# A change to a kernel

A Trainium2 kernel in raw Bass. Each change is traced through the code before it is run; then its result is given, and at the end why.

## The inputs

The reference program's inputs, by name, type and shape:

~~~text
L0_attn_x: float32 [8, 1024, 256]
L0_attn_Wq: float32 [256, 256]
L0_attn_bq: float32 [256]
L0_attn_Wk: float32 [256, 256]
L0_attn_bk: float32 [256]
L0_attn_Wv: float32 [256, 256]
L0_attn_bv: float32 [256]
L0_attn_Wp: float32 [256, 256]
L0_attn_bp: float32 [256]
L0_attn_rel_bias_table: float32 [32, 16]
L0_ffn_col_emb: float32 [16, 256]
L0_ffn_gate_w1: float32 [256, 128]
L0_ffn_gate_b1: float32 [128]
L0_ffn_gate_w2: float32 [128, 16]
L0_ffn_gate_b2: float32 [16]
L0_ffn_W_cols: float32 [16, 256, 64]
L0_ffn_b_cols: float32 [16, 64]
L0_ffn_proj_w: float32 [1024, 256]
L0_ffn_proj_b: float32 [256]
L0_ffn_ln_g: float32 [256]
L0_ffn_ln_b: float32 [256]
~~~

## The kernel

This version passes the check below. Parts that the changes do not touch are left out, as marked.

~~~python
from contextlib import ExitStack
import numpy as np
import concourse.bass as bass
from concourse import mybir
from concourse.alu_op_type import AluOpType as ALU
F32 = mybir.dt.float32
BF16 = mybir.dt.bfloat16
ACT = mybir.ActivationFunctionType
AX = mybir.AxisListType
P = 128
B, T, C = 8, 1024, 256
H, D = 16, 16
GH = 4
NG = H // GH
NT = T // P
CT = 2
CH = CT * P
NC = T // CH
KC = C // P
E = 16
N = 64
EM = E * N // P
BUCKETS = 32
LOWEST = -3.0e38
OFF = -1.0e30
STACK = 6 * D
Q_PARTS = (0, 0, 0, 1, 1, 2)
K_PARTS = (0, 1, 2, 0, 1, 0)
LEAD = NG + 1
HALF = 512
EXTRA = E
QKV = 3 * C + EXTRA
STEPS = [
# ... lines 34 to 37 left out
NS = len(STEPS)
SLOTS = NS * GH
BIASED = [0, 1, 2, 6, 7, 8, 9]
LAST_STEP = (2, NS - 1)
RING = 3
PROBS = 4
SETUP = 2
ROW_TILES = [
# ... lines 46 to 53 left out
EARLY, LATE = range(3), range(3, len(ROW_TILES))
ALL_ROWS = [(h, k) for ks in (EARLY, LATE) for h in range(GH) for k in ks]
ROW_AT = {row: at for at, row in enumerate(ALL_ROWS)}
FIRST_LATE = (0, LATE[0])
PV_AFTER = 8
SPREAD = 4
SHEAR = 3 * P
N_OFF = 512
CHOSEN_STEPS = 8
NORM_STEPS = 5
M_PIECE = 2
C_PIECES = CT * EM // M_PIECE
N_PIECES = 2
BESIDE = {1: [('columns', 3)],
# ... lines 68 to 94 left out
OPENING = [("columns", 0), ("columns", 1), ("columns", 2)]
NEURONS = [("neurons", (k, m)) for k in range(EM // N_PIECES) for m in range(N_PIECES)]
FIRST = ["stats", "center", "x_turn", "qk_begun 0", "qk 0", "qk_begun 1", "qk 1", "v 0", "v 1", "hidden", "gate"]
BETWEEN = ["next center", "choose", "next x_turn", "qk_turn 0", "left 0", "middle 0", "later stats", "tie",
           "next qk_begun 0", "next qk 0", "qk_turn 1", "left 1", "choice", "middle 1", "next qk_begun 1", "next qk 1",
           "mask_turn", "next v 0", "next v 1", "next hidden", "next gate"]
FINAL = [stage for stage in BETWEEN if stage.split()[0] not in ("next", "later")]
CLOSING = [("load", None), ("load_v", None), ("neurons", (0, 0)), ("neurons", (0, 1)), ("pv", NS - 1), ("o_out", 1),
# ... lines 103 to 105 left out
FRONT = {"x_turn", "qk_begun", "qk", "v", "hidden", "gate", "choose", "tie", "qk_turn", "left", "middle"}
FRONT_AHEAD = {"stats", "center"}
FRONT_BEHIND = {"choice", "mask_turn"}
FFN = {"ffn_in", "skip", "neurons"}
FFN_LATER = {"columns", "y2_stats", "finish", "rest_in"}
BANKED = {"x_turn", "qk", "v", "gate", "qk_turn", "mask_turn", "o_turn", "shift_turn",
          "columns", "y_turn", "project"}
PE_TIME = {"score": 2, "pv": 9, "columns": 9, "neurons": 10, "x_turn": 4, "qk": 9, "v": 9, "qk_begun": 9,
           "project_begun": 9, "hidden": 9, "qk_turn": 4, "mask_turn": 2, "o_turn": 4, "y_turn": 4,
           "project": 9}
DVE_TIME = {"score": 2, "center": 7, "qk": 6, "v": 5, "gate": 1, "choose": 3, "tie": 4, "choice": 3,
# ... lines 117 to 119 left out
    for at, (stage, arg) in enumerate(plan):
# ... lines 121 to 125 left out
    for at, p in enumerate(plan):
# ... lines 127 to 137 left out
NEEDS = {"qk_begun": "x_turn", "qk": "x_turn", "v": "x_turn", "hidden": "x_turn",
# ... lines 139 to 141 left out
    def __init__(self):
        self.stages, self.banks, self.rings, self.used = [], 0, 0, {}
    def add(self, stage, g, arg=None):
        needs = self.used.get(NEEDS.get(stage))
        if stage in ("left", "middle"):
# ... lines 147 to 178 left out
        def here(stage):
            return (has_front if stage in FRONT
                    else batch + (g + LEAD + 1) // NC < B if stage in FRONT_AHEAD
                    else batch + (g + LEAD - 1) // NC < B if stage in FRONT_BEHIND else has_ffn if stage in FFN else has_later if stage in FFN_LATER
                    else has_next if stage in ("widen", "shift", "shift_turn")
                    else has_load if stage in ("load_q", "load_k", "load", "load_v")
                    else (g == NG - 1 or (g == 0 and batch > 0)) if stage in ("y_turn", "project_begun", "project")
                    else True)
# ... lines 187 to 189 left out
        for stage, arg in plan:
# ... lines 191 to 199 left out
    def add(stage, g):
        stage, *arg = stage.removeprefix("next ").removeprefix("later ").split()
        o.add(stage, g, int(arg[0]) if arg else None)
    def between(g, beside):
        for stage in BETWEEN:
            at = g + {"next": 1, "later": 2}.get(stage.split()[0], 0)
            if at < 0:
                add(stage, at)
            for stage, at, arg in beside.get(stage, []):
                o.add(stage, at, arg)
    for stage in FIRST:
# ... lines 211 to 226 left out
    for stage, arg in [("columns", k) for k in range(C_PIECES)]:
        o.add(stage, -1, arg)
    done = early
    for at, (stage, arg) in enumerate(plan):
        o.add(stage, 0 if stage in FRONT_AHEAD else -1, arg)
# ... lines 232 to 238 left out
def layer_kernel(nc, a, out):
    ctx = ExitStack()
    with ctx:
        def sb(name, shape, dt=F32):
            return ctx.enter_context(nc.sbuf_tensor(name, shape, dt))
        def pb(name, shape, dt=F32):
            return ctx.enter_context(nc.psum_tensor(name, shape, dt))
        def sem(name):
            return ctx.enter_context(nc.semaphore(name))
        kept_d = nc.dram_tensor("kept_d", (B, NC, P, 2, CT * C), F32, kind="Internal").ap()
        parts_d = nc.dram_tensor("parts_d", (B, 3, 2 * KC, P, T), BF16, kind="Internal").ap()
        v_d = nc.dram_tensor("v_d", (B, P, NT, C), F32, kind="Internal").ap()
        rest_d = nc.dram_tensor("rest_d", (B, P, NT, C), F32, kind="Internal").ap()
        offsets_d = nc.dram_tensor("offsets_d", (2, H, N_OFF), F32, kind="Internal").ap()
        sheared_d = nc.dram_tensor("sheared_d", (2, H, P, SHEAR), F32, kind="Internal").ap()
        ident = sb("ident", [P, P])
        ident_b = sb("ident_b", [P, P], BF16)
# ... lines 256 to 261 left out
        b_qkv = sb("b_qkv", [P, 3 * C])
        b_gate = sb("b_gate", [P, E])
        b_hid = sb("b_hid", [P, 1])
        b_cols = sb("b_cols", [P, EM])
        b_proj = sb("b_proj", [P, C])
        gain = sb("gain", [P, C])
        b_rest = sb("b_rest", [P, C])
        rank = sb("rank", [P, E])
        power = sb("power", [P, CT])
        rotary = sb("rotary", [P, NT, 3, D // 2])
        pick = sb("pick", [E, EM * P], BF16)
# ... lines 273 to 283 left out
        skip = again[:, 0, :].rearrange("p (t f) -> p t f", f=C)
        ffn_t = again[:, 1, :].rearrange("p (k n) -> p k n", n=CH)
        def normed(g):
            return (skip, ffn_t) if g == -LEAD else (xn, xn_t)
        rest = sb("rest", [P, CT, C])
        qk = sb("qk", [P, CT, 2 * C])
        rot = sb("rot", [P, CT, 2 * C])
# ... lines 291 to 308 left out
        act_t = sb("act_t", [P, EM, CH])
        y2 = sb("y2", [P, CT, C])
# ... lines 311 to 315 left out
        stack_k = [sb(f"stack_k{i}", [STACK + 3, GH, T], BF16) for i in range(2)]
        v_in = sb("v_in", [P, NT, GH * D])
        v_aug = [sb(f"v_aug{i}", [P, NT, GH, 32]) for i in range(2)]
# ... lines 319 to 327 left out
        y_t = sb("y_t", [P, KC, CH])
        result = sb("result", [P, 2, CT, C])
        ring = [pb(f"scores{i}", [P, HALF]) for i in range(RING)]
        row_ring = [pb(f"rows{i}", [P, 512]) for i in range(2)]
        o_bank = pb("o_bank", [P, HALF])
        bank_pair = [pb(f"bank{i}", [P, 512]) for i in range(2)]
        weights_in = sem("weights_in")
        columns_in = sem("columns_in")
        filled = sem("filled")
        embedded = sem("embedded")
        rest_bias = sem("rest_bias")
        cast = sem("cast")
        offsets_made = sem("offsets_made")
        offsets_out = sem("offsets_out")
        sheared = sem("sheared")
# ... lines 343 to 393 left out
        result_out = [sem(f"result_out{i}") for i in range(2)]
        parts_of_run = [prologue(), iteration(0), iteration(1), iteration(B - 2), iteration(B - 1)]
        LOOPS = B - 3
        assert parts_of_run[2].banks % 2 == 0 and parts_of_run[2].rings % RING == 0
        def run(engine, body):
            banks, rings = 0, 0
            for order, b in zip(parts_of_run, (-1, 0, None, B - 2, B - 1)):
                if b is None:
                    with engine.Fori(1, 1 + LOOPS) as b:
                        half = order.banks // 2
                        body(order.stages, b, (b * half + (banks // 2 - half + SETUP), banks % 2),
                             (b * order.rings + (rings - order.rings), rings % RING))
                    banks += LOOPS * order.banks
                    rings += LOOPS * order.rings
                else:
                    body(order.stages, b, (banks // 2 + SETUP, banks % 2), (rings, rings % RING))
                    banks += order.banks
                    rings += order.rings
        def bank_use(bank_n, use):
            return (use + bank_n[1]) % 2, bank_n[0] + (use + bank_n[1]) // 2
        def projected(b, g):
            return b if g == NG - 1 else b - 1
        def chunk_of(b, g):
            n = g + LEAD
            if isinstance(b, int) and b < 0:
                return n // NC, n % NC, n
            fb, c = b + n // NC, n % NC
            return fb, c, fb * NC + c
        def ffn_of(b, g, ahead):
            m = g + ahead
            if isinstance(b, int) and b < 0:
                return m // NC, m % NC, m
            fb, c = b + m // NC, m % NC
            return fb, c, fb * NC + c
        def next_group(b, g):
            ab, ag = (0, 0) if g < 0 else (b, g + 1) if g + 1 < NG else (b + 1, 0)
            return ab, ag, ab * NG + ag
        def loaded_group(b, g):
            tb, tg = (0, g + 2) if g < 0 else (b, g + 2) if g + 2 < NG else (b + 1, g + 2 - NG)
            return tb, tg, tb * NG + tg
        def wait(eng, s, value):
            if not isinstance(value, int) or value > 0:
                eng.wait_ge(s, value)
        def alone(eng):
            eng.sem_inc(counted, 1)
        block = ctx.enter_context(nc.Block())
        @block.sync
        def _(sp):
            def every(ap1d, n):
                return bass.AP(ap1d.tensor, 0, [[0, P], [1, n]])
            x_v = a["x"].rearrange("b (c t p) f -> b c p t f", c=NC, p=P)
            out_v = out.rearrange("b (c t p) f -> b c p t f", c=NC, p=P)
            def load_x(fb, c):
                wait(sp, xn_ready, fb * NC + c - 1)
                alone(sp)
                sp.dma_start(x[:, c % 2], x_v[fb, c]).then_inc(x_in[c % 2], 16)
            first_in = [
                (ident[:, :], a["ident"]), (rank[:, :], every(a["rank"], E)),
                (rotary[:, :, :, :], a["rotary"]),
                (w_qkv[:, :, 0:C], a["Wq"].rearrange("(k p) n -> p k n", p=P)),
                (w_qkv[:, :, C:2 * C], a["Wk"].rearrange("(k p) n -> p k n", p=P)),
                (w_qkv[:, :, 2 * C:3 * C], a["Wv"].rearrange("(k p) n -> p k n", p=P)),
                (b_qkv[:, 0:C], every(a["bq"], C)), (b_qkv[:, C:2 * C], every(a["bk"], C)),
                (b_qkv[:, 2 * C:3 * C], every(a["bv"], C)),
                (w_hid[:, :, :], a["gate_w1"].rearrange("(k p) n -> p k n", p=P)),
                (b_hid[:, :], a["gate_b1"].rearrange("(p o) -> p o", o=1)),
                (w_gate[:, :], a["gate_w2"]), (b_gate[:, :], every(a["gate_b2"], E)),
                (b_proj[:, :], every(a["proj_b"], C)), (gain[:, :], every(a["ln_g"], C)),
                (b_rest[:, :], every(a["bp"], C)), (skip[:, 0, :], every(a["ln_b"], C)),
                (act_t[0:E, 0, :], a["col_emb"]),
                (act_t[0:E, 1:5, :].rearrange("p m n -> p (m n)"), a["pick"]),
                (y2[0:BUCKETS, 0, 0:H], a["rel_bias_table"]),
                (qk[0:BUCKETS + 1, :, :], a["offset_picks"])]
            assert len(first_in) == LOADS
            with nc.allow_non_contiguous_dma(reason="one bias per partition, once"):
                for dst, src in first_in:
                    sp.dma_start(dst, src).then_inc(weights_in, 16)
                load_x(0, 0)
                load_x(0, 1)
                sp.dma_start(w_out[:, :, :], a["Wp"].rearrange("(k p) n -> p k n", p=P)).then_inc(columns_in, 16)
                sp.dma_start(w_proj[:, :, :], a["proj_w"].rearrange("(m p) n -> p m n", p=P)) \
                    .then_inc(columns_in, 16)
                for k in range(KC):
                    sp.dma_start(w_cols[:, k, :].rearrange("p (c n) -> p c n", n=N),
                                 a["W_cols"][:, k * P:(k + 1) * P, :].rearrange("c p n -> p c n")) \
                        .then_inc(columns_in, 16)
                sp.dma_start(b_cols[:, :], bass.AP(a["b_cols"].tensor, 0, [[1, P], [P, EM]])) \
                    .then_inc(columns_in, 16)
            sp.sem_inc(result_out[0], 16)
            sp.sem_inc(result_out[1], 16)
            sp.wait_ge(offsets_made, 2)
            sp.dma_start(offsets_d.rearrange("r h n -> h r n"), rot[0:H, :, :]).then_inc(offsets_out, 16)
            sp.wait_ge(offsets_out, 16)
            for r in range(2):
                sp.dma_start(sheared_d[r], bass.AP(offsets_d.tensor, r * (H * N_OFF + P),
                                                   [[N_OFF, H], [0, P], [1, SHEAR]])).then_inc(sheared, 16)
            def load_near():
                sp.wait_ge(sheared, 32)
                for r, near in enumerate((near_cols, near_rows)):
                    sp.dma_start(near[:, :, :], bass.AP(sheared_d.tensor, r * H * P * SHEAR + P - r,
                                                        [[SHEAR - 1, P], [P * SHEAR, H], [1, 2 * P]])) \
                        .then_inc(near_in, 16)
            def load_half(tb, tg, part, of, at, stack, landed):
                lanes = slice((tg % 2) * GH * D, (tg % 2 + 1) * GH * D)
                times = slice(part * HALF, (part + 1) * HALF)
                for r in range(2 * 3):
                    src = parts_d[tb, of[r], at + tg // 2, lanes, times].rearrange("(d h) t -> d h t", d=D)
                    sp.dma_start(stack[tg % 2][r * D:(r + 1) * D, :, times], src).then_inc(landed[tg % 2], 16)
            def body(stages, b, bank_n, ring_n):
                for stage, g, arg, banks, rings, needs in stages:
# ... lines 504 to 533 left out
                    elif stage == "load_v":
                        tb, tg, ti = loaded_group(b, g)
                        sp.wait_ge(v_out, (tb + 1) * (NC * 16))
                        alone(sp)
                        wait(sp, v_aug_ready, ti)
                        alone(sp)
                        sp.dma_start(v_in[:, :, :], v_d[tb, :, :, tg * GH * D:(tg + 1) * GH * D]) \
# ... lines 541 to 545 left out
                    elif stage == "x_turn":
# ... lines 547 to 549 left out
                            sp.dma_start(kept_d[fb, c], kept[:, :, :]).then_inc(kept_out, 16)
                        if not isinstance(n, int) or n + 2 < B * NC:
                            load_x(*((fb, c + 2) if c + 2 < NC else (fb + 1, c + 2 - NC)))
                    elif stage == "middle" and arg == 1:
                        for i, ready in enumerate((hi_ready, mid_ready, lo_ready)):
                            sp.wait_ge(ready, n * CT + CT)
                            alone(sp)
# ... lines 557 to 560 left out
                    elif stage == "ffn_in":
                        mb, mc, m = ffn_of(b, g, 2)
                        sp.wait_ge(kept_out, m * 16)
                        alone(sp)
                        wait(sp, moments2_ready, m)
                        alone(sp)
                        sp.dma_start(again[:, :, :], kept_d[mb, mc]).then_inc(kept_in, 16)
                    elif stage == "rest_in":
                        mb, mc, m = ffn_of(b, g, 1)
                        wait(sp, rest_out, m * 16)
                        alone(sp)
                        sp.dma_start(rest[:, :, :], x_v[mb, mc]).then_inc(x_again, 16)
# ... lines 573 to 582 left out
                    elif stage == "y_turn" and arg == 0:
                        sp.wait_ge(rest_out, (b + 1) * (NC * 16))
                        for k in range(2):
                            sp.wait_ge(result_out[k], b * (NC // 2 * 16) + 16)
                            alone(sp)
                            sp.dma_start(result[:, k], rest_d[b, :, k * CT:(k + 1) * CT, :]) \
                                .then_inc(rest_in_done[k], 16)
                    elif stage == "project":
                        pb = projected(b, g)
                        sp.wait_ge(bank_drained[i], use + 2)
                        alone(sp)
                        sp.dma_start(out_v[pb, arg], result[:, arg % 2]).then_inc(result_out[arg % 2], 16)
                        k = arg + 1
                        if 2 <= k < NC:
                            sp.wait_ge(result_out[k % 2], pb * (NC // 2 * 16) + (k // 2 + 1) * 16)
                            alone(sp)
                            sp.dma_start(result[:, k % 2], rest_d[pb, :, k * CT:(k + 1) * CT, :]) \
                                .then_inc(rest_in_done[k % 2], 16)
            run(sp, body)
            for i in range(2):
                sp.wait_ge(result_out[i], 16 + B * NC // 2 * 16)
                sp.wait_ge(parts_out[i], B * NC * 16)
            sp.wait_ge(parts_out[2], B * NC * 16)
# ... lines 606 to 609 left out
        def _(pool):
            fills = [(power[:, :], -0.5), (maxima[:, :, :], LOWEST),
                     (y2[BUCKETS:BUCKETS + 1, 0, 0:H], LOWEST)]
            for i in range(2):
                fills += [(v_aug[i][:, :, :, :], 0.0), (v_aug[i][:, :, :, D:D + 1], 1.0),
                          (stack_k[i][STACK:STACK + 3], 1.0)]
            assert len(fills) == FILLS
            for k, (dst, value) in enumerate(fills):
                wait(pool, filled, k)
                pool.memset(dst, value).then_inc(filled, 1)
            pool.wait_ge(embedded, 1)
            pool.tensor_scalar(norm[0:E, 1, 0:1], norm[0:E, 0, 0:1], 1e-24, None, ALU.max).then_inc(embedded, 1)
            pool.wait_ge(embedded, 2)
            pool.tensor_tensor(norm[0:E, 2, 0:1], norm[0:E, 1, 0:1], power[0:E, 0:1], ALU.pow) \
                .then_inc(embedded, 1)
            pool.wait_ge(weights_in, LOADS * 16)
            pool.tensor_tensor(b_rest[:, :], b_rest[:, :], skip[:, 0, :], ALU.add).then_inc(rest_bias, 1)
            pool.wait_ge(rest_bias, 1)
            pool.wait_ge(embedded, 4)
            def body(stages, b, bank_n, ring_n):
                for stage, g, arg, banks, rings, needs in stages:
# ... lines 631 to 635 left out
                    if stage == "stats":
                        wait(pool, rstd_ready, n)
                        pool.wait_ge(moments_ready, n + 1)
                        alone(pool)
# ... lines 640 to 654 left out
                    elif stage == "x_turn":
# ... lines 656 to 666 left out
                        alone(pool)
                        wait(pool, chosen, n * CHOSEN_STEPS - (CHOSEN_STEPS - 1))
                        pool.tensor_tensor(norm[:, 4, :], norm[:, 3, :], power[:, :], ALU.pow) \
                            .then_inc(norm_step, 1)
                    elif stage == "skip":
                        mb, mc, m = ffn_of(b, g, 2)
                        wait(pool, kept_in, m * 16)
                        for t in range(CT):
                            ins = pool.tensor_tensor(skip[:, t, :], skip[:, t, :], b_proj[:, :], ALU.add)
                        ins.then_inc(skip_ready, 1)
                    elif stage == "qk":
                        t = arg
                        q4 = qk[:, t, :].rearrange("p (h s e) -> p h s e", s=2, e=D // 2)
                        q5 = qk[:, t, :].rearrange("p (g h s e) -> p g h s e", h=GH, s=2, e=D // 2)
                        r5 = rot[:, t, :].rearrange("p (g s e h) -> p g h s e", h=GH, s=2, e=D // 2)
                        def turned(k):
                            return rotary[:, c * CT + t, k, :].rearrange("p (g h e) -> p g h e", g=1, h=1) \
                                .to_broadcast((P, 2 * NG, GH, D // 2))
                        pool.wait_ge(bank_drained[i], use + 2)
                        wait(pool, hi_ready, n * CT + (t + 1 - CT))
                        pool.tensor_tensor(r5[:, :, :, 0, :], q5[:, :, :, 1, :], turned(2), ALU.mult)
                        pool.tensor_tensor(r5[:, :, :, 1, :], q5[:, :, :, 0, :], turned(1), ALU.mult) \
                            .then_inc(rope_step, 1)
                        pool.wait_ge(rope_step, n * (2 * CT) + (2 * t + 1))
                        pool.tensor_tensor(q4, q4, rotary[:, c * CT + t, 0, :].rearrange("p (h s e) -> p h s e", h=1, s=1)
                                           .to_broadcast((P, 2 * H, 2, D // 2)), ALU.mult).then_inc(rope_step, 1)
                        pool.wait_ge(rope_step, n * (2 * CT) + (2 * t + 2))
# ... lines 694 to 702 left out
                    elif stage == "middle":
                        t = arg
                        pool.wait_ge(mid_ready, n * CT + (t + 1))
                        wait(pool, parts_out[2], n * 16)
                        pool.tensor_tensor(parts[2][:, :, t * P:(t + 1) * P], left[:, :, :],
                                           parts[1][:, :, t * P:(t + 1) * P], ALU.subtract).then_inc(lo_ready, 1)
                    elif stage == "widen":
                        pool.wait_ge(v_in_done, gi * 16 + 16)
                        wait(pool, probs_used, (gi - 1) * NS + PROBS)
                        alone(pool)
                        pool.tensor_copy(v_aug[ag % 2][:, :, :, 0:D],
                                         v_in[:, :, :].rearrange("p t (h d) -> p t h d", d=D)) \
                            .then_inc(v_aug_ready, 1)
                    elif stage == "y2_stats":
                        mb, mc, m = ffn_of(b, g, 1)
                        wait(pool, rstd2_ready, m)
                        pool.wait_ge(moments2_ready, m + 1)
                        alone(pool)
# ... lines 721 to 727 left out
        def _(act):
            act.sem_inc(bank_drained[0], 1)
            act.sem_inc(bank_drained[1], 1)
            act.sem_inc(ring_drained, RING)
            act.sem_inc(o_out, 1)
            act.wait_ge(weights_in, LOADS * 16)
            act.activation(ident_b[:, :], ident[:, :], ACT.Copy).then_inc(cast, 1)
            act.activation(pick[:, :], act_t[0:E, 1:5, :].rearrange("p m n -> p (m n)"), ACT.Copy) \
                .then_inc(cast, 1)
            for r in range(2):
                act.wait_ge(bank_filled[r], 1)
                act.activation(rot[0:H, r, :], bank_pair[r][0:H, :], ACT.Copy).then_inc(offsets_made, 1)
                act.wait_ge(offsets_made, r + 1)
                act.sem_inc(bank_drained[r], 1)
            act.wait_ge(bank_filled[0], 2)
            act.activation(w_qkv[:, :, 3 * C:QKV], bank_pair[0][:, 0:KC * E].rearrange("p (k e) -> p k e", e=E),
                           ACT.Copy).then_inc(cast, 1)
            act.wait_ge(cast, 3)
            act.sem_inc(bank_drained[0], 1)
            act.sem_inc(bank_drained[1], 1)
            act.wait_ge(offsets_out, 16)
            def body(stages, b, bank_n, ring_n):
                for stage, g, arg, banks, rings, needs in stages:
                    fb, c, n = chunk_of(b, g)
# ... lines 752 to 755 left out
                    if stage == "score":
                        s, h = arg
                        if s in BIASED:
                            act.wait_ge(ring_biased, b * (NG * GH * len(BIASED))
                                        + (g * GH * len(BIASED) + BIASED.index(s) * GH + h + 1))
                        else:
# ... lines 762 to 768 left out
                    elif stage == "o_out":
                        k = b * (2 * NG) + (2 * g + arg)
                        act.wait_ge(probs_used, b * (NG * NS) + (g * NS + LAST_STEP[arg] + 1 + PROBS))
                        act.wait_ge(inv_ready, k + 1)
                        act.activation(o_sb[:, :], o_bank[:, :], ACT.Copy).then_inc(o_out, 1)
                    elif stage == "x_turn":
                        act.wait_ge(bank_filled[i], use + 1)
                        wait(act, kept_out, (n - 1) * 16)
                        for t in range(CT):
                            ins = act.activation(normed(g)[1][:, :, t * P:(t + 1) * P],
                                                 bank[:, t * C:(t + 1) * C].rearrange("p (k n) -> p k n", n=P),
                                                 ACT.Copy)
                        ins.then_inc(bank_drained[i], 1)
                    elif stage == "hidden":
                        act.wait_ge(ring_filled, tile_n + 1)
                        act.activation(hid_t[:, :], ring[(rings + ring_n[1]) % RING][:, 0:CH], ACT.Gelu,
                                       bias=b_hid[:, 0:1]).then_inc(ring_drained, 1)
                    elif stage == "gate":
                        act.wait_ge(bank_drained[i], use + 2)
# ... lines 788 to 792 left out
                    elif stage == "qk_turn":
                        t = arg
                        act.wait_ge(bank_filled[i], use + 1)
                        wait(act, parts_out[0], n * 16)
                        act.activation(parts[0][:, :, t * P:(t + 1) * P],
                                       bank[:, :].rearrange("p (q n) -> p q n", n=P), ACT.Copy) \
                            .then_inc(hi_ready, 1)
                    elif stage == "middle":
                        t = arg
                        j, turned = bank_use(bank_n, needs)
                        act.wait_ge(bank_drained[j], turned + 2)
                        wait(act, parts_out[1], n * 16)
                        act.activation(parts[1][:, :, t * P:(t + 1) * P], left[:, :, :], ACT.Copy) \
                            .then_inc(mid_ready, 1)
                    elif stage == "mask_turn":
                        act.wait_ge(bank_filled[i], use + 1)
                        act.activation(others_t[:, c, :], bank[0:E, 0:CH], ACT.Copy).then_inc(bank_drained[i], 1)
                    elif stage == "shift_turn":
                        act.wait_ge(bank_filled[i], use + 1)
                        wait(act, shift_in, gi * 48)
                        act.activation(shift_t[:, :], bank[:, :].bitcast(BF16)[0:3 * GH * NT, 0:P], ACT.Copy) \
                            .then_inc(bank_drained[i], 1)
                    elif stage == "neurons" and arg[1] == N_PIECES - 1:
                        if g == -2 and arg[0] == 0:
                            act.wait_ge(columns_in, LATE_LOADS * 16)
                        act.wait_ge(ring_filled, tile_n + 1)
                        for m in range(N_PIECES):
# ... lines 820 to 830 left out
            run(act, body)
        @block.tensor
        def _(pe):
            pe.wait_ge(weights_in, LOADS * 16)
            pe.wait_ge(filled, FILLS)
            for r in range(2):
                pe.wait_ge(bank_drained[r], 1)
                pe.matmul(bank_pair[r][0:H, :], y2[0:BUCKETS + 1, 0, 0:H], qk[0:BUCKETS + 1, r, :],
                          start=True, stop=True).then_inc(bank_filled[r], 1)
            pe.wait_ge(bank_drained[0], 2)
# ... lines 841 to 844 left out
            ins.then_inc(bank_filled[0], 1)
            pe.wait_ge(cast, 3)
            pe.nop().then_inc(bank_filled[1], 1)
            pe.sem_inc(probs_used, PROBS)
            def body(stages, b, bank_n, ring_n):
                for stage, g, arg, banks, rings, needs in stages:
# ... lines 851 to 855 left out
                    G = b * NG + g
# ... lines 857 to 888 left out
                    elif stage == "row":
                        h, k = arg
                        i = gi * len(ALL_ROWS) + ROW_AT[arg]
                        loads = ab * (NG // 2) + (ag // 2 + 1)
                        if ROW_AT[arg] == 0:
                            pe.wait_ge(q_early[ag % 2], loads * (6 * 16))
                            pe.wait_ge(k_early[ag % 2], loads * (6 * 16))
                        if arg == FIRST_LATE:
# ... lines 897 to 903 left out
                    elif stage == "x_turn":
                        pe.wait_ge(xn_ready, n + 1)
                        for t in range(CT):
                            for k in range(KC):
                                ins = pe.transpose(bank[:, (t * KC + k) * P:(t * KC + k + 1) * P],
                                                   normed(g)[0][:, t, k * P:(k + 1) * P], ident[:, :])
                        ins.then_inc(bank_filled[i], 1)
                    elif stage in ("qk_begun", "qk", "v"):
                        cols = slice(2 * C, QKV) if stage == "v" else slice(0, 2 * C)
                        for k in {"qk_begun": (0,), "qk": (1,), "v": (0, 1)}[stage]:
                            ins = pe.matmul(bank[:, 0:cols.stop - cols.start],
                                            normed(g)[1][:, k, arg * P:(arg + 1) * P], w_qkv[:, k, cols],
                                            start=(k == 0), stop=(k == KC - 1))
# ... lines 917 to 946 left out
                    elif stage == "neurons":
                        part, m = arg
                        mb, mc, m_at = ffn_of(b, g, 2)
                        if g == -2 and arg == (0, 0):
                            pe.wait_ge(columns_in, LATE_LOADS * 16)
                        if arg == (0, 0):
                            wait(pe, kept_in, m_at * 16)
                        if m == 0:
                            pe.wait_ge(ring_drained, tile_n + 1)
# ... lines 956 to 993 left out
        def _(dve):
            dve.sem_inc(rows_drained, 2)
            dve.sem_inc(inv_ready, 1)
            dve.wait_ge(weights_in, LOADS * 16)
            emb = act_t[0:E, 0, :]
            dve.tensor_tensor_reduce(y2n[0:E, 0, :], emb, emb, 1.0, 0.0, ALU.mult, ALU.add,
                                     norm[0:E, 0, 0:1]).then_inc(embedded, 1)
            dve.wait_ge(embedded, 3)
            dve.tensor_scalar(y2n[0:E, 1, :], emb, norm[0:E, 2, 0:1], None, ALU.mult).then_inc(embedded, 1)
            dve.wait_ge(filled, FILLS)
            dve.wait_ge(bank_filled[0], 2)
            dve.wait_ge(bank_filled[1], 1)
            def each(col):
                return col.rearrange("p (t o) -> p t o", o=1).to_broadcast((P, CT, E))
            def body(stages, b, bank_n, ring_n):
                for stage, g, arg, banks, rings, needs in stages:
# ... lines 1010 to 1028 left out
                    elif stage == "row":
# ... lines 1030 to 1034 left out
                        if ROW_AT[arg] == 0:
                            wait(dve, shift_step, gi * 6)
                            alone(dve)
                        dve.wait_ge(rows_filled, i + 1)
# ... lines 1039 to 1053 left out
                    elif stage == "shift":
                        step = lambda k: dve.wait_ge(shift_step, gi * 6 + k)
                        dve.wait_ge(rows_drained, gi * len(ALL_ROWS) + (len(ALL_ROWS) + 2))
                        dve.tensor_reduce(shift[:, :], maxima[:, :, :].rearrange("p k j -> p j k"), AX.X, ALU.max,
                                          negate=True).then_inc(shift_step, 1)
# ... lines 1059 to 1080 left out
                    elif stage == "stats":
# ... lines 1082 to 1086 left out
                        alone(dve)
                        wait(dve, norm_step, n * NORM_STEPS - 2)
                        alone(dve)
                        for t in range(CT):
                            ins = dve.bn_aggr(moments[:, t, :], stats[:, t, :])
                        ins.then_inc(moments_ready, 1)
                    elif stage == "center":
                        dve.wait_ge(rstd_ready, n + 1)
                        wait(dve, kept_out, (n - 1) * 16)
                        for t in range(CT):
                            ins = dve.tensor_scalar(normed(g)[0][:, t, :], x[:, c % 2, t, :], moments[:, t, 0:1],
                                                    rstd[:, t:t + 1], ALU.subtract, ALU.mult)
                        ins.then_inc(xn_ready, 1)
                    elif stage == "qk":
                        dve.wait_ge(bank_filled[i], use + 1)
                        wait(dve, rot_ready, n * CT + (arg + 1 - CT))
                        dve.tensor_tensor(qk[:, arg, :], bank[:, :], b_qkv[:, 0:2 * C], ALU.add) \
                            .then_inc(bank_drained[i], 1)
                    elif stage == "v":
                        dve.wait_ge(bank_filled[i], use + 1)
                        wait(dve, v_out, n * 16)
                        dve.tensor_tensor(v[:, arg, :], bank[:, 0:C], b_qkv[:, 2 * C:3 * C], ALU.add) \
                            .then_inc(v_ready, 1)
                        dve.wait_ge(norm_step, n * NORM_STEPS + 5)
# ... lines 1111 to 1147 left out
                    elif stage == "left":
                        i, use = bank_use(bank_n, needs)
                        bank = bank_pair[i]
                        dve.wait_ge(hi_ready, n * CT + (arg + 1))
                        wait(dve, lo_ready, n * CT + arg)
                        dve.tensor_tensor(left[:, :, :], bank[:, :].rearrange("p (q n) -> p q n", n=P),
                                          parts[0][:, :, arg * P:(arg + 1) * P], ALU.subtract) \
# ... lines 1155 to 1176 left out
                    elif stage == "finish":
                        mb, mc, m = ffn_of(b, g, 1)
                        dve.wait_ge(rstd2_ready, m + 1)
                        wait(dve, rest_all, m)
                        for t in range(CT):
                            ins = dve.tensor_scalar(y2n[:, t, :], y2[:, t, :], moments2[:, t, 0:1],
                                                    rstd2[:, t:t + 1], ALU.subtract, ALU.mult)
                        ins.then_inc(y2n_ready, 1)
                    elif stage == "project":
                        dve.wait_ge(bank_filled[i], use + 1)
                        dve.wait_ge(rest_in_done[arg % 2], projected(b, g) * (NC // 2 * 16) + (arg // 2 + 1) * 16)
                        sum_ = result[:, arg % 2].rearrange("p t n -> p (t n)")
                        dve.tensor_tensor(sum_, bank[:, :], sum_, ALU.add) \
                            .then_inc(bank_drained[i], 1)
            run(dve, body)
LOADS = 21
LATE_LOADS = KC + 3
FILLS = 9
_INS = {
    "x": "L0_attn_x", "Wq": "L0_attn_Wq", "bq": "L0_attn_bq", "Wk": "L0_attn_Wk", "bk": "L0_attn_bk",
    "Wv": "L0_attn_Wv", "bv": "L0_attn_bv", "Wp": "L0_attn_Wp", "bp": "L0_attn_bp",
    "rel_bias_table": "L0_attn_rel_bias_table", "col_emb": "L0_ffn_col_emb", "gate_w1": "L0_ffn_gate_w1",
    "gate_b1": "L0_ffn_gate_b1", "gate_w2": "L0_ffn_gate_w2", "gate_b2": "L0_ffn_gate_b2",
    "W_cols": "L0_ffn_W_cols", "b_cols": "L0_ffn_b_cols", "proj_w": "L0_ffn_proj_w",
# ... lines 1201 to 1207 left out
    rotary = np.stack([cos, sin, -sin], axis=1).reshape(NT, P, 3, D // 2).transpose(1, 0, 2, 3)
# ... lines 1209 to 1227 left out
def kernel(**inputs):
# ... lines 1229 to 1233 left out
    for name, arr in list(given.items()) + list(shape_constants().items()):
        arrays[f"in_{name}_dram"] = arr
        args[name] = nc.dram_tensor(f"in_{name}_dram", arr.shape, mybir.dt.from_np(arr.dtype),
                                    kind="ExternalInput").ap()
    out = nc.dram_tensor("out_0_dram", (B, T, C), F32, kind="ExternalOutput").ap()
# ... lines 1239 to 1242 left out
~~~

## The check

Each version is built for the chip and then run in the instruction-level simulator with its race detector on. The run must end, and the outputs must be finite and agree with the reference within bounds. A version can fail by a data race, a semaphore race, a deadlock, NaN or inf, wrong values, a read of memory that it has not written, or a refusal by the build. The simulator fills memory that was never written with NaN and refuses most reads of bytes that still belong to an earlier tile.

## Change 1, to the kernel above

~~~diff
--- before.py
+++ after.py
@@ -331,7 +331,10 @@
         row_ring = [pb(f"rows{i}", [P, 512]) for i in range(2)]
         o_bank = pb("o_bank", [P, HALF])
         bank_pair = [pb(f"bank{i}", [P, 512]) for i in range(2)]
+        setup_in = sem("setup_in")
+        qk_weights_in = sem("qk_weights_in")
         weights_in = sem("weights_in")
+        padded = sem("padded")
         columns_in = sem("columns_in")
         filled = sem("filled")
         embedded = sem("embedded")
@@ -447,29 +450,38 @@
                 wait(sp, xn_ready, fb * NC + c - 1)
                 alone(sp)
                 sp.dma_start(x[:, c % 2], x_v[fb, c]).then_inc(x_in[c % 2], 16)
-            first_in = [
-                (ident[:, :], a["ident"]), (rank[:, :], every(a["rank"], E)),
-                (rotary[:, :, :, :], a["rotary"]),
+            qk_weights = [
                 (w_qkv[:, :, 0:C], a["Wq"].rearrange("(k p) n -> p k n", p=P)),
                 (w_qkv[:, :, C:2 * C], a["Wk"].rearrange("(k p) n -> p k n", p=P)),
+                (b_qkv[:, 0:C], every(a["bq"], C)), (b_qkv[:, C:2 * C], every(a["bk"], C)),
+                (rotary[:, :, :, :], a["rotary"])]
+            first_weights = [
                 (w_qkv[:, :, 2 * C:3 * C], a["Wv"].rearrange("(k p) n -> p k n", p=P)),
-                (b_qkv[:, 0:C], every(a["bq"], C)), (b_qkv[:, C:2 * C], every(a["bk"], C)),
                 (b_qkv[:, 2 * C:3 * C], every(a["bv"], C)),
                 (w_hid[:, :, :], a["gate_w1"].rearrange("(k p) n -> p k n", p=P)),
                 (b_hid[:, :], a["gate_b1"].rearrange("(p o) -> p o", o=1)),
                 (w_gate[:, :], a["gate_w2"]), (b_gate[:, :], every(a["gate_b2"], E)),
+                (rank[:, :], every(a["rank"], E)),
                 (b_proj[:, :], every(a["proj_b"], C)), (gain[:, :], every(a["ln_g"], C)),
-                (b_rest[:, :], every(a["bp"], C)), (skip[:, 0, :], every(a["ln_b"], C)),
-                (act_t[0:E, 0, :], a["col_emb"]),
-                (act_t[0:E, 1:5, :].rearrange("p m n -> p (m n)"), a["pick"]),
-                (y2[0:BUCKETS, 0, 0:H], a["rel_bias_table"]),
-                (qk[0:BUCKETS + 1, :, :], a["offset_picks"])]
-            assert len(first_in) == LOADS
+                (b_rest[:, :], every(a["bp"], C)), (result[:, 0, 0, :], every(a["ln_b"], C))]
+            assert len(qk_weights) == QK_LOADS and len(first_weights) == LOADS
+            load_x(0, 0)
+            for dst, src in qk_weights:
+                sp.dma_start(dst, src).then_inc(qk_weights_in, 16)
+            load_x(0, 1)
             with nc.allow_non_contiguous_dma(reason="one bias per partition, once"):
-                for dst, src in first_in:
+                for dst, src in first_weights:
                     sp.dma_start(dst, src).then_inc(weights_in, 16)
-                load_x(0, 0)
-                load_x(0, 1)
+            sp.sem_inc(result_out[0], 16)
+            sp.sem_inc(result_out[1], 16)
+            sp.wait_ge(offsets_made, 2)
+            sp.dma_start(offsets_d.rearrange("r h n -> h r n"),
+                         y[0:H, 0:4, :].rearrange("h (r a) c -> h r (a c)", r=2)).then_inc(offsets_out, 16)
+            sp.wait_ge(offsets_out, 16)
+            for r in range(2):
+                sp.dma_start(sheared_d[r], bass.AP(offsets_d.tensor, r * (H * N_OFF + P),
+                                                   [[N_OFF, H], [0, P], [1, SHEAR]])).then_inc(sheared, 16)
+            def load_late():
                 sp.dma_start(w_out[:, :, :], a["Wp"].rearrange("(k p) n -> p k n", p=P)).then_inc(columns_in, 16)
                 sp.dma_start(w_proj[:, :, :], a["proj_w"].rearrange("(m p) n -> p m n", p=P)) \
                     .then_inc(columns_in, 16)
@@ -477,16 +489,9 @@
                     sp.dma_start(w_cols[:, k, :].rearrange("p (c n) -> p c n", n=N),
                                  a["W_cols"][:, k * P:(k + 1) * P, :].rearrange("c p n -> p c n")) \
                         .then_inc(columns_in, 16)
-                sp.dma_start(b_cols[:, :], bass.AP(a["b_cols"].tensor, 0, [[1, P], [P, EM]])) \
-                    .then_inc(columns_in, 16)
-            sp.sem_inc(result_out[0], 16)
-            sp.sem_inc(result_out[1], 16)
-            sp.wait_ge(offsets_made, 2)
-            sp.dma_start(offsets_d.rearrange("r h n -> h r n"), rot[0:H, :, :]).then_inc(offsets_out, 16)
-            sp.wait_ge(offsets_out, 16)
-            for r in range(2):
-                sp.dma_start(sheared_d[r], bass.AP(offsets_d.tensor, r * (H * N_OFF + P),
-                                                   [[N_OFF, H], [0, P], [1, SHEAR]])).then_inc(sheared, 16)
+                with nc.allow_non_contiguous_dma(reason="one bias per partition, once"):
+                    sp.dma_start(b_cols[:, :], bass.AP(a["b_cols"].tensor, 0, [[1, P], [P, EM]])) \
+                        .then_inc(columns_in, 16)
             def load_near():
                 sp.wait_ge(sheared, 32)
                 for r, near in enumerate((near_cols, near_rows)):
@@ -550,6 +555,8 @@
                             sp.dma_start(kept_d[fb, c], kept[:, :, :]).then_inc(kept_out, 16)
                         if not isinstance(n, int) or n + 2 < B * NC:
                             load_x(*((fb, c + 2) if c + 2 < NC else (fb + 1, c + 2 - NC)))
+                        if g == 1 - LEAD:
+                            load_late()
                     elif stage == "middle" and arg == 1:
                         for i, ready in enumerate((hi_ready, mid_ready, lo_ready)):
                             sp.wait_ge(ready, n * CT + CT)
@@ -610,21 +617,15 @@
         def _(pool):
             fills = [(power[:, :], -0.5), (maxima[:, :, :], LOWEST),
                      (y2[BUCKETS:BUCKETS + 1, 0, 0:H], LOWEST)]
-            for i in range(2):
-                fills += [(v_aug[i][:, :, :, :], 0.0), (v_aug[i][:, :, :, D:D + 1], 1.0),
-                          (stack_k[i][STACK:STACK + 3], 1.0)]
             assert len(fills) == FILLS
-            for k, (dst, value) in enumerate(fills):
-                wait(pool, filled, k)
+            for dst, value in fills:
                 pool.memset(dst, value).then_inc(filled, 1)
+            pool.wait_ge(filled, FILLS)
             pool.wait_ge(embedded, 1)
             pool.tensor_scalar(norm[0:E, 1, 0:1], norm[0:E, 0, 0:1], 1e-24, None, ALU.max).then_inc(embedded, 1)
             pool.wait_ge(embedded, 2)
             pool.tensor_tensor(norm[0:E, 2, 0:1], norm[0:E, 1, 0:1], power[0:E, 0:1], ALU.pow) \
                 .then_inc(embedded, 1)
-            pool.wait_ge(weights_in, LOADS * 16)
-            pool.tensor_tensor(b_rest[:, :], b_rest[:, :], skip[:, 0, :], ALU.add).then_inc(rest_bias, 1)
-            pool.wait_ge(rest_bias, 1)
             pool.wait_ge(embedded, 4)
             def body(stages, b, bank_n, ring_n):
                 for stage, g, arg, banks, rings, needs in stages:
@@ -670,6 +671,11 @@
                             .then_inc(norm_step, 1)
                     elif stage == "skip":
                         mb, mc, m = ffn_of(b, g, 2)
+                        if g == -2:
+                            pool.wait_ge(weights_in, LOADS * 16)
+                            pool.tensor_tensor(b_rest[:, :], b_rest[:, :], result[:, 0, 0, :], ALU.add) \
+                                .then_inc(rest_bias, 1)
+                            pool.wait_ge(rest_bias, 1)
                         wait(pool, kept_in, m * 16)
                         for t in range(CT):
                             ins = pool.tensor_tensor(skip[:, t, :], skip[:, t, :], b_proj[:, :], ALU.add)
@@ -683,6 +689,8 @@
                             return rotary[:, c * CT + t, k, :].rearrange("p (g h e) -> p g h e", g=1, h=1) \
                                 .to_broadcast((P, 2 * NG, GH, D // 2))
                         pool.wait_ge(bank_drained[i], use + 2)
+                        if g == -LEAD and t == 0:
+                            pool.wait_ge(qk_weights_in, QK_LOADS * 16)
                         wait(pool, hi_ready, n * CT + (t + 1 - CT))
                         pool.tensor_tensor(r5[:, :, :, 0, :], q5[:, :, :, 1, :], turned(2), ALU.mult)
                         pool.tensor_tensor(r5[:, :, :, 1, :], q5[:, :, :, 0, :], turned(1), ALU.mult) \
@@ -707,6 +715,8 @@
                         pool.tensor_tensor(parts[2][:, :, t * P:(t + 1) * P], left[:, :, :],
                                            parts[1][:, :, t * P:(t + 1) * P], ALU.subtract).then_inc(lo_ready, 1)
                     elif stage == "widen":
+                        if g == -1:
+                            pool.wait_ge(padded, PADS)
                         pool.wait_ge(v_in_done, gi * 16 + 16)
                         wait(pool, probs_used, (gi - 1) * NS + PROBS)
                         alone(pool)
@@ -730,22 +740,27 @@
             act.sem_inc(bank_drained[1], 1)
             act.sem_inc(ring_drained, RING)
             act.sem_inc(o_out, 1)
-            act.wait_ge(weights_in, LOADS * 16)
-            act.activation(ident_b[:, :], ident[:, :], ACT.Copy).then_inc(cast, 1)
-            act.activation(pick[:, :], act_t[0:E, 1:5, :].rearrange("p m n -> p (m n)"), ACT.Copy) \
-                .then_inc(cast, 1)
+            act.dma_start(qk[0:BUCKETS + 1, :, :], a["offset_picks"]).then_inc(setup_in, 16)
+            act.dma_start(y2[0:BUCKETS, 0, 0:H], a["rel_bias_table"]).then_inc(setup_in, 16)
+            act.dma_start(act_t[0:E, 0, :], a["col_emb"]).then_inc(setup_in, 16)
+            act.dma_start(ident[:, :], a["ident"]).then_inc(setup_in, 16)
+            act.dma_start(act_t[0:E, 1:5, :].rearrange("p m n -> p (m n)"), a["pick"]).then_inc(setup_in, 16)
+            act.wait_ge(setup_in, SETUP_LOADS * 16)
             for r in range(2):
                 act.wait_ge(bank_filled[r], 1)
-                act.activation(rot[0:H, r, :], bank_pair[r][0:H, :], ACT.Copy).then_inc(offsets_made, 1)
+                act.activation(y[0:H, 2 * r:2 * r + 2, :].rearrange("h a c -> h (a c)"), bank_pair[r][0:H, :],
+                               ACT.Copy).then_inc(offsets_made, 1)
                 act.wait_ge(offsets_made, r + 1)
                 act.sem_inc(bank_drained[r], 1)
             act.wait_ge(bank_filled[0], 2)
             act.activation(w_qkv[:, :, 3 * C:QKV], bank_pair[0][:, 0:KC * E].rearrange("p (k e) -> p k e", e=E),
                            ACT.Copy).then_inc(cast, 1)
+            act.activation(ident_b[:, :], ident[:, :], ACT.Copy).then_inc(cast, 1)
+            act.activation(pick[:, :], act_t[0:E, 1:5, :].rearrange("p m n -> p (m n)"), ACT.Copy) \
+                .then_inc(cast, 1)
             act.wait_ge(cast, 3)
             act.sem_inc(bank_drained[0], 1)
             act.sem_inc(bank_drained[1], 1)
-            act.wait_ge(offsets_out, 16)
             def body(stages, b, bank_n, ring_n):
                 for stage, g, arg, banks, rings, needs in stages:
                     fb, c, n = chunk_of(b, g)
@@ -780,6 +795,8 @@
                                                  ACT.Copy)
                         ins.then_inc(bank_drained[i], 1)
                     elif stage == "hidden":
+                        if g == -LEAD:
+                            act.wait_ge(weights_in, LOADS * 16)
                         act.wait_ge(ring_filled, tile_n + 1)
                         act.activation(hid_t[:, :], ring[(rings + ring_n[1]) % RING][:, 0:CH], ACT.Gelu,
                                        bias=b_hid[:, 0:1]).then_inc(ring_drained, 1)
@@ -831,7 +848,7 @@
             run(act, body)
         @block.tensor
         def _(pe):
-            pe.wait_ge(weights_in, LOADS * 16)
+            pe.wait_ge(setup_in, SETUP_LOADS * 16)
             pe.wait_ge(filled, FILLS)
             for r in range(2):
                 pe.wait_ge(bank_drained[r], 1)
@@ -890,6 +907,8 @@
                         h, k = arg
                         i = gi * len(ALL_ROWS) + ROW_AT[arg]
                         loads = ab * (NG // 2) + (ag // 2 + 1)
+                        if g < 0 and ROW_AT[arg] == 0:
+                            pe.wait_ge(padded, PADS)
                         if ROW_AT[arg] == 0:
                             pe.wait_ge(q_early[ag % 2], loads * (6 * 16))
                             pe.wait_ge(k_early[ag % 2], loads * (6 * 16))
@@ -910,6 +929,10 @@
                         ins.then_inc(bank_filled[i], 1)
                     elif stage in ("qk_begun", "qk", "v"):
                         cols = slice(2 * C, QKV) if stage == "v" else slice(0, 2 * C)
+                        if g == -LEAD and stage != "qk":
+                            pe.wait_ge(qk_weights_in, QK_LOADS * 16)
+                        if g == -LEAD and stage == "v":
+                            pe.wait_ge(weights_in, LOADS * 16)
                         for k in {"qk_begun": (0,), "qk": (1,), "v": (0, 1)}[stage]:
                             ins = pe.matmul(bank[:, 0:cols.stop - cols.start],
                                             normed(g)[1][:, k, arg * P:(arg + 1) * P], w_qkv[:, k, cols],
@@ -994,10 +1017,16 @@
         def _(dve):
             dve.sem_inc(rows_drained, 2)
             dve.sem_inc(inv_ready, 1)
-            dve.wait_ge(weights_in, LOADS * 16)
+            for i in range(2):
+                dve.memset(v_aug[i][:, :, :, :], 0.0).then_inc(padded, 1)
+            dve.wait_ge(setup_in, SETUP_LOADS * 16)
             emb = act_t[0:E, 0, :]
             dve.tensor_tensor_reduce(y2n[0:E, 0, :], emb, emb, 1.0, 0.0, ALU.mult, ALU.add,
                                      norm[0:E, 0, 0:1]).then_inc(embedded, 1)
+            dve.wait_ge(padded, 2)
+            for i in range(2):
+                dve.memset(v_aug[i][:, :, :, D:D + 1], 1.0).then_inc(padded, 1)
+                dve.memset(stack_k[i][STACK:STACK + 3], 1.0).then_inc(padded, 1)
             dve.wait_ge(embedded, 3)
             dve.tensor_scalar(y2n[0:E, 1, :], emb, norm[0:E, 2, 0:1], None, ALU.mult).then_inc(embedded, 1)
             dve.wait_ge(filled, FILLS)
@@ -1099,11 +1128,15 @@
                         ins.then_inc(xn_ready, 1)
                     elif stage == "qk":
                         dve.wait_ge(bank_filled[i], use + 1)
+                        if g == -LEAD and arg == 0:
+                            dve.wait_ge(qk_weights_in, QK_LOADS * 16)
                         wait(dve, rot_ready, n * CT + (arg + 1 - CT))
                         dve.tensor_tensor(qk[:, arg, :], bank[:, :], b_qkv[:, 0:2 * C], ALU.add) \
                             .then_inc(bank_drained[i], 1)
                     elif stage == "v":
                         dve.wait_ge(bank_filled[i], use + 1)
+                        if g == -LEAD and arg == 0:
+                            dve.wait_ge(weights_in, LOADS * 16)
                         wait(dve, v_out, n * 16)
                         dve.tensor_tensor(v[:, arg, :], bank[:, 0:C], b_qkv[:, 2 * C:3 * C], ALU.add) \
                             .then_inc(v_ready, 1)
@@ -1189,9 +1222,12 @@
                         dve.tensor_tensor(sum_, bank[:, :], sum_, ALU.add) \
                             .then_inc(bank_drained[i], 1)
             run(dve, body)
-LOADS = 21
+SETUP_LOADS = 5
+QK_LOADS = 5
+LOADS = 11
+PADS = 6
 LATE_LOADS = KC + 3
-FILLS = 9
+FILLS = 3
 _INS = {
     "x": "L0_attn_x", "Wq": "L0_attn_Wq", "bq": "L0_attn_bq", "Wk": "L0_attn_Wk", "bk": "L0_attn_bk",
     "Wv": "L0_attn_Wv", "bv": "L0_attn_bv", "Wp": "L0_attn_Wp", "bp": "L0_attn_bp",
~~~

### Trace

1. The hunks in order.
- New semaphores `setup_in`, `qk_weights_in`, `padded`.
- SP prologue: loads split into `qk_weights` (5) and `first_weights` (11). `ln_b` lands in `result[:, 0, 0, :]` instead of `skip`. The `offsets_d` store reads `y[0:H, 0:4, :]` instead of `rot`. The `columns_in` loads move into `load_late`.
- SP "x_turn": `load_late()` at `g == 1 - LEAD`, which is -4.
- Pool prologue: three fills remain, `wait(pool, filled, k)` goes, one `wait_ge(filled, FILLS)` follows. The `b_rest` add leaves.
- Pool "skip": the `b_rest` add at `g == -2`. Pool "qk" waits on `qk_weights_in`. "widen" waits on `padded`.
- ACT prologue: five DMAs on `setup_in`, offsets copied into `y`, two casts moved later, `act.wait_ge(offsets_out, 16)` removed. "hidden" waits on `weights_in`.
- PE: the prologue waits on `setup_in` instead of `weights_in`. New waits in "row", "qk_begun", "v".
- DVE: six memsets on `padded`, wait on `setup_in`, new waits in "qk" and "v".
- Constants 5, 5, 11, 6 and `FILLS = 3`.

2. Counts. `qk_weights`: Wq, Wk, bq, bk, rotary make 5, total 80. `first_weights`: Wv, bv, w_hid, b_hid, w_gate, b_gate, rank, b_proj, gain, b_rest, ln_b make 11, total 176. ACT issues 5, total 80. 5 + 11 + 5 = 21, the old `LOADS`. `padded` gets 2 + 4 = 6. `columns_in` gets 2 + KC + 1 = 5. Each wait is for the full total, which matters because the Trainium skill, "DMA: Bandwidth & Descriptors", states that partial counts on a shared semaphore do not prove any DMA landed. `dve.wait_ge(padded, 2)` sits before the later four increments are issued, so only the two zero fills can meet it.

3. Legality. That page names ACT as an HWDGE issuer for plain copies without cast; these five had the same operands on SP. They now stand outside `allow_non_contiguous_dma`. Their last dimensions are contiguous runs of H, C, 1024 or 128 elements; the one-element rows (`b_hid`, `b_cols`) stay inside the block. `stack_k[i][STACK:STACK + 3]` starts at partition 96, a quadrant start, for the DVE memset. `y` is declared in omitted lines; `y[0:H, 2r:2r+2, :]` needs 2·C = 512 columns to match the bank.

4. Can a prologue wait hang? PE: `setup_in` 80, `filled` 3, `bank_drained[r]` 1, all supplied without PE. ACT copies, raises `offsets_made` to 2 and `bank_drained[0]` to 2. `cast` still gets three increments, now all after `bank_filled[0] >= 2`; PE waits `cast >= 3` only after `ins.then_inc(bank_filled[0], 1)`. `embedded` runs DVE 1, Pool 2, Pool 3, DVE 4. No cycle arises.

5. Pool fills without the chain. `power`, `maxima` and `y2[32:33]` are disjoint, and `y2[0:BUCKETS]` from the ACT DMA covers partitions 0 to 31. `pool.wait_ge(filled, FILLS)` precedes the read of `power`. This closes.

6. What does PE's prologue read after `pe.wait_ge(bank_drained[0], 2)`? Lines 841 to 844 are left out. ACT copies their result, `bank_pair[0][:, 0:KC * E]`, into `w_qkv[:, :, 3 * C:QKV]`. The wait on `weights_in` formerly covered every load of `first_in`. Now only `qk`, `y2`, `act_t` and `ident` are covered. `col_emb` in `act_t[0:E, 0, :]` has shape E × 256, which fits a KC × E result, and `ident` is covered. PE has no printed wait on `embedded` before those lines. The operands cannot be confirmed from printed lines, so no fault is claimed.

7. First readers of `qk_weights`. PE "qk_begun" waits 80 at `g == -5`, before "qk" in `FIRST`. DVE "qk 0" waits before reading `b_qkv[:, 0:2 * C]`. Pool waits before `turned(...)`. These waits are direct.

8. First readers of `first_weights`. PE and DVE wait 176 at "v" of `g == -5`; "hidden" and "gate" follow "v 1" in `FIRST`, so `w_hid`, `w_gate`, `b_gate`, `rank` are covered on those queues. ACT waits before `b_hid`. Pool reads `b_proj` in "skip"; its new wait is at `g == -2`, where `ffn_of(b, -2, 2)` gives m = 0, the first chunk. Pool is also covered earlier: its "qk" at `g == -4` waits `bank_drained[i]` from a DVE add issued after DVE's wait of 176.

9. `skip` at `g == -5`. `normed(-LEAD)` writes `skip` from DVE "center". The `ln_b` DMA no longer targets it, so that conflict is gone with the move.

10. `result[:, 0, 0, :]`. The DMA writes it, Pool reads it at `g == -2` after waiting 176. The next writer is SP "y_turn 0": `sp.dma_start(result[:, k], rest_d[...])` after `sp.wait_ge(rest_out, (b + 1) * (NC * 16))`, 64 for b = 0. Is the read ordered before it? `pool.wait_ge(rest_bias, 1)` completes the add before Pool's next instruction, whose `skip_ready` increment gates the FFN chunk. `rest_out` counts stores into `rest_d` of chunks 0 to 3, which follow "finish"; their lines are omitted. `result_out` 16 is pre-raised and adds nothing. The chain through `skip_ready` appears to order it.

11. The removed `act.wait_ge(offsets_out, 16)`. It protected `rot`, which the store no longer reads. Is the store's read of `y[0:H, 0:4]` ordered before the first attention write of `y`? SP keeps `sp.wait_ge(offsets_out, 16)` before `run(sp, body)`. Every `load_half` and "load_v" DMA is issued after it, and attention output depends on `q_early`, `k_early` and `v_in_done`. The write is therefore downstream of the completed store.

12. Staging reuse. DVE "qk 0" writes `qk[:, 0]`, which PE's offsets matmul read; DVE waits `bank_filled[0] >= 2` and `bank_filled[1] >= 1` first, and "qk" waits on a later bank fill. `act_t` is rewritten in ACT "neurons", after `act.wait_ge(cast, 3)` and long after DVE's read counted in `embedded` 4, which Pool waits for. `ident_b` is ready at `pe.wait_ge(cast, 3)`.

13. `padded`. Pool "widen" at `g == -1` is group 0 by `next_group`, and waits 6 before writing `v_aug[0][..., 0:D]`. PE waits 6 at the first "row" with `g < 0`, before reading rows 96 to 98 of `stack_k`; "pv" comes later on PE. `load_half` writes rows 0 to 95, disjoint from the memset. Does any DMA write rows 96 to 98? The shift loads are omitted; they follow DVE "shift", which depends on `rows_filled` from PE after its wait of 6.

14. `load_late`. `between` runs "next x_turn" at `at = g + 1`, so -4 occurs once, in the prologue only. PE and ACT wait `columns_in` 80 at `g == -2`, later in stage order. SP reaches -4 on waits fed by chunks 0 and 1, none needing `columns_in`. `w_proj` and `w_out` are read after "neurons".

15. Weighing. No printed line yields a certain fault. The riskiest new access is the write into `result[:, 0]` against Pool's late read, closed by `pool.wait_ge(rest_bias, 1)` with the `rest_out` wait. Residual doubt lies in omitted readers of `first_weights` and in lines 841 to 844, where a data race would be the form. The version should pass.

Verdict before the run: it passes the check (chance of passing: 70 in 100).

### Result

The version failed with a data race.

~~~text
RaceCondition: Serialization hazard (Pool instruction with Q7 core 2 writing SBUF partitions 32-47 then Pool instruction with Q7 core 0 writing SBUF partitions 32-47): the earlier instruction is Pool instruction #6 and engine Pool is only synchronized with Pool instructions through #4 when the current instruction issues; two Q7 cores both reading, or both writing, the same 16 SBUF partitions at the same time can corrupt data and hang the Pool engine (seen on trn2 hardware). Make the Pool engine wait for the earlier instruction's completion before it issues the current one.
Earlier instruction:
I-1873 :  PL Memset out=[dt.float32@maxima_set:[[96, 128], [1, 96]]] mode=Const constant=4284592614  update:S[filled]++1
Current instruction:
I-1874 :  PL Memset out=[dt.float32@y2_set+16384:[[512, 1], [1, 16]]] mode=Const constant=4284592614  update:S[filled]++1
~~~

## Trying a fix

The earlier instruction, I-1873, is Pool #6, the memset of `maxima` on 128 partitions; core 2 writes partitions 32-47. The current one, I-1874, writes `y2[BUCKETS:BUCKETS + 1, 0, 0:H]`. BUCKETS is 32 and the cores count from the operand's start, so core 0 writes partition 32, in the same 16. Pool is synchronized only through #4. Separate tensors do not help. The change removed `wait(pool, filled, k)`; its `wait_ge(filled, FILLS)` comes after all three fills. The third fill must wait for `filled` 2. Putting the old wait back in the loop gives that and also covers a reordered list. The other printed Pool writes start at partition 0, where each core keeps its own 16 partitions; the new memsets at partition 96 run on DVE.

~~~diff
--- before.py
+++ after.py
@@ -619,5 +619,6 @@
                      (y2[BUCKETS:BUCKETS + 1, 0, 0:H], LOWEST)]
             assert len(fills) == FILLS
-            for dst, value in fills:
+            for k, (dst, value) in enumerate(fills):
+                wait(pool, filled, k)
                 pool.memset(dst, value).then_inc(filled, 1)
             pool.wait_ge(filled, FILLS)
~~~

The loop now waits for `filled` 1 before the `maxima` fill and 2 before the `y2` fill, so #6 has completed when core 0 starts on partition 32. Each wait counts fills already issued, so it cannot hang, and the total stays 3 for `FILLS`. No buffer is added. What remains is a second fault hidden behind this early stop, most likely in left-out readers of the split loads or in the reuse of `y` and `result`; the printed waits cover those seen. Chance of passing: 82 in 100.

The patched version passed the check.

The run confirms that the restored waits end the reported hazard and that no further fault shows in the simulator; the patched version was not run on a chip. The patch cures the fault. It adds one wait more than needed: at `k` = 1 the `maxima` fill waits for `power`, although both start at partition 0, so their possible overlap is given up. The rest of the change stays in place.

## Why change 1 failed

The deciding rule comes from the message: two Q7 cores must not both write the same 16 partitions at once, even where the bytes are disjoint. The Trainium skill, "GPSIMD Engine Reference", shows why issue order is not enough: a core starts the next Pool instruction while other cores may still be writing the previous one. Before the change, `wait(pool, filled, k)` held each fill until the earlier ones had completed. The message says that this can corrupt data and hang the Pool engine, as seen on trn2 hardware; this kernel was not run on a chip.

The trace in hindsight. Step 5 went wrong in "This closes." That "`power`, `maxima` and `y2[32:33]` are disjoint" holds for the bytes, but the step treated byte overlap as the only hazard between neighbouring Pool instructions and never asked which Q7 core serves each memset.

The printed code showed the warning sign: a one-partition fill starting at `BUCKETS = 32` directly behind a 128-partition Pool fill, with the only wait between them deleted. That consecutive Pool instructions are no barrier between cores should have kept the step open.

Step 15 inherited the error with "No printed line yields a certain fault". The counts in step 2 (80, 176, 80, 21, 6, 5) recount correctly. The trace named no second fault; the doubts of steps 6 and 10 raised nothing in the simulator run of the patched version.

To carry over. When a change removes completion waits between consecutive Pool instructions, compare their partition ranges as well as their bytes: two writes, or two reads, that reach the same 16 partitions through different Q7 cores need a wait for the earlier instruction's completion, even when the tensors differ. The message shows this here for fills that start at partitions 0 and 32. A read of what a different core wrote in the preceding Pool instruction needs such a wait too.
